# Hat-function stage of the deformable sampling: the work shared between the Vector engine and GpSimd is redistributed

A Trainium2 kernel in raw Bass, reviewed for correctness before it was run.

## The reference

~~~python
import numpy as np
import jax
import jax.numpy as jnp
def _softmax(x, axis=-1):
    return jax.nn.softmax(x, axis=axis)
def _gelu(x):
    return jax.nn.gelu(x, approximate=True)
def _silu(x):
    return jax.nn.silu(x)
def _sigmoid(x):
    return jax.nn.sigmoid(x)
def _layernorm(x, axis=-1, eps=1e-05):
    m = jnp.mean(x, axis=axis, keepdims=True)
    v = jnp.var(x, axis=axis, keepdims=True)
    return (x - m) / jnp.sqrt(v + eps)
def _scatter_add(tgt, idx, src, axis=0):
    return tgt.at[idx].add(src)
def _segment_sum(src, seg, n):
    return jax.ops.segment_sum(src, seg, n)
kernel_name = 'mk_conv_attn_hybrid_d2_conv_nhwc256_r2_672dbb'
def setup_inputs(seed: int=0):
    np.random.seed(seed)
    _w = jnp.asarray
    def _rec_inputs():
        import jax
        import jax.numpy as jnp
        _gk = jax.random.key(seed)
        x = -0.0002928 + 1 * jax.random.normal(jax.random.fold_in(_gk, 1), (4, 32, 32, 128), jnp.float32)
        return x
    x = _rec_inputs()
    def _L0_conv_setup():
        import jax, jax.numpy as jnp
        import numpy as np
        import math
        B, H, W, CIN = (4, 32, 32, 128)
        G, C, K = (8, 32, 9)
        MAX_SCALE = 6.0
        def _dcn_sample(v, deform, weights):
            b_, h_, w_, g_, c_ = v.shape
            ww = jnp.arange(w_, dtype=v.dtype)[None, None, :, None, None]
            hh = jnp.arange(h_, dtype=v.dtype)[None, :, None, None, None]
            px = ww + deform[..., 0]
            py = hh + deform[..., 1]
            x0 = jnp.floor(px)
            y0 = jnp.floor(py)
            wx1 = px - x0
            wx0 = 1.0 - wx1
            wy1 = py - y0
            wy0 = 1.0 - wy1
            bidx = jnp.arange(b_)[:, None, None, None, None]
            gidx = jnp.arange(g_)[None, None, None, :, None]
            def gather(yi, xi):
                valid = ((yi >= 0) & (yi < h_) & (xi >= 0) & (xi < w_)).astype(v.dtype)
                yc = jnp.clip(yi, 0, h_ - 1).astype(jnp.int32)
                xc = jnp.clip(xi, 0, w_ - 1).astype(jnp.int32)
                return v[bidx, yc, xc, gidx] * valid[..., None]
            samp = gather(y0, x0) * (wy0 * wx0)[..., None] + gather(y0, x0 + 1) * (wy0 * wx1)[..., None] + gather(y0 + 1, x0) * (wy1 * wx0)[..., None] + gather(y0 + 1, x0 + 1) * (wy1 * wx1)[..., None]
            return jnp.einsum('bhwgkc,bhwgk->bhwgc', samp, weights)
        key = jax.random.key(seed)
        ks = jax.random.split(key, 10)
        s = 0.02
        x = jax.random.normal(ks[0], (B, H, W, CIN), dtype=jnp.float32)
        v_w = jax.random.normal(ks[1], (CIN, G * C), dtype=jnp.float32) * s
        v_b = jax.random.normal(ks[2], (G * C,), dtype=jnp.float32) * s
        qd_w = jax.random.normal(ks[3], (CIN, G * K * 2), dtype=jnp.float32) * s
        qd_b = jax.random.normal(ks[4], (G * K * 2,), dtype=jnp.float32) * s
        qs_w = jax.random.normal(ks[5], (CIN, G * K), dtype=jnp.float32) * s
        qw_w = jax.random.normal(ks[6], (CIN, G * K), dtype=jnp.float32) * s
        qw_b = jax.random.normal(ks[7], (G * K,), dtype=jnp.float32) * s
        out_w = jax.random.normal(ks[8], (G * C, CIN), dtype=jnp.float32) * s
        out_b = jax.random.normal(ks[9], (CIN,), dtype=jnp.float32) * s
        n = int(math.isqrt(K))
        d = np.linspace(-1.0, 1.0, n, dtype=np.float32)
        gx, gy = np.meshgrid(d, d, indexing='xy')
        prior = jnp.asarray(np.stack([gx, gy], axis=-1).reshape(1, 1, 1, 1, K, 2))
        sc = np.array([(i + 1) / G - 0.0001 for i in range(G)], dtype=np.float32)
        dscale = jnp.asarray(np.log(sc / (1.0 - sc)).reshape(1, 1, 1, G, 1, 1))
        return dict(x=x, v_w=v_w, v_b=v_b, qd_w=qd_w, qd_b=qd_b, qs_w=qs_w, qw_w=qw_w, qw_b=qw_b, out_w=out_w, out_b=out_b, prior=prior, dscale=dscale)
    _L0_conv_all = _L0_conv_setup()
    _L0_conv_in = {k: v for k, v in _L0_conv_all.items() if k in ('v_w', 'v_b', 'qd_w', 'qd_b', 'qs_w', 'qw_w', 'qw_b', 'out_w', 'out_b', 'prior', 'dscale')}
    del _L0_conv_all
    def _L1_attn_setup():
        import jax, jax.numpy as jnp
        import numpy as np
        HEADS, DIM_HEAD = (8, 32)
        BASE_TEMP, EPSILON = (0.5, 1e-06)
        key = jax.random.key(seed)
        ks = jax.random.split(key, 6)
        s = lambda k, sh, fan: jax.random.normal(k, sh, jnp.float32) * fan ** (-0.5)
        return {'x': jax.random.normal(ks[0], (2, 50000, 128), jnp.float32), 'W_x': s(ks[1], (256, 128), 128), 'b_x': jnp.zeros((256,), jnp.float32), 'W_slice': s(ks[2], (32, 32), 32), 'b_slice': jnp.zeros((32,), jnp.float32), 'W_temp': s(ks[3], (1, 32), 32), 'b_temp': jnp.zeros((1,), jnp.float32), 'W_out': s(ks[4], (128, 256), 256), 'b_out': jnp.zeros((128,), jnp.float32)}
    _L1_attn_all = _L1_attn_setup()
    _L1_attn_in = {k: v for k, v in _L1_attn_all.items() if k in ('W_x', 'b_x', 'W_slice', 'b_slice', 'W_temp', 'b_temp', 'W_out', 'b_out')}
    del _L1_attn_all
    def _L1_ffn_setup():
        import jax, jax.numpy as jnp
        import numpy as np
        TOP_K = 2
        LN_EPS = 1e-05
        key = jax.random.key(seed)
        ks = jax.random.split(key, 8)
        B, S, D, E, H = (16, 512, 128, 8, 512)
        x = jax.random.normal(ks[0], (B, S, D), dtype=jnp.float32)
        Wr = jax.random.normal(ks[1], (D, E), dtype=jnp.float32) * 0.1
        br = jnp.zeros((E,), dtype=jnp.float32)
        ln_g = jnp.ones((E, D), dtype=jnp.float32)
        ln_b = jnp.zeros((E, D), dtype=jnp.float32)
        W1 = jax.random.normal(ks[2], (E, D, H), dtype=jnp.float32) * (1.0 / np.sqrt(D))
        b1 = jnp.zeros((E, H), dtype=jnp.float32)
        W2 = jax.random.normal(ks[3], (E, H, D), dtype=jnp.float32) * (1.0 / np.sqrt(H))
        b2 = jnp.zeros((E, D), dtype=jnp.float32)
        return {'x': x, 'Wr': Wr, 'br': br, 'ln_g': ln_g, 'ln_b': ln_b, 'W1': W1, 'b1': b1, 'W2': W2, 'b2': b2}
    _L1_ffn_all = _L1_ffn_setup()
    _L1_ffn_in = {k: v for k, v in _L1_ffn_all.items() if k in ('Wr', 'br', 'ln_g', 'ln_b', 'W1', 'b1', 'W2', 'b2')}
    del _L1_ffn_all
    return {'x': x, 'L0_conv_v_w': _L0_conv_in['v_w'], 'L0_conv_v_b': _L0_conv_in['v_b'], 'L0_conv_qd_w': _L0_conv_in['qd_w'], 'L0_conv_qd_b': _L0_conv_in['qd_b'], 'L0_conv_qs_w': _L0_conv_in['qs_w'], 'L0_conv_qw_w': _L0_conv_in['qw_w'], 'L0_conv_qw_b': _L0_conv_in['qw_b'], 'L0_conv_out_w': _L0_conv_in['out_w'], 'L0_conv_out_b': _L0_conv_in['out_b'], 'L0_conv_prior': _L0_conv_in['prior'], 'L0_conv_dscale': _L0_conv_in['dscale'], 'L1_attn_W_x': _L1_attn_in['W_x'], 'L1_attn_b_x': _L1_attn_in['b_x'], 'L1_attn_W_slice': _L1_attn_in['W_slice'], 'L1_attn_b_slice': _L1_attn_in['b_slice'], 'L1_attn_W_temp': _L1_attn_in['W_temp'], 'L1_attn_b_temp': _L1_attn_in['b_temp'], 'L1_attn_W_out': _L1_attn_in['W_out'], 'L1_attn_b_out': _L1_attn_in['b_out'], 'L1_ffn_Wr': _L1_ffn_in['Wr'], 'L1_ffn_br': _L1_ffn_in['br'], 'L1_ffn_ln_g': _L1_ffn_in['ln_g'], 'L1_ffn_ln_b': _L1_ffn_in['ln_b'], 'L1_ffn_W1': _L1_ffn_in['W1'], 'L1_ffn_b1': _L1_ffn_in['b1'], 'L1_ffn_W2': _L1_ffn_in['W2'], 'L1_ffn_b2': _L1_ffn_in['b2']}
def reference(x, L0_conv_v_w, L0_conv_v_b, L0_conv_qd_w, L0_conv_qd_b, L0_conv_qs_w, L0_conv_qw_w, L0_conv_qw_b, L0_conv_out_w, L0_conv_out_b, L0_conv_prior, L0_conv_dscale, L1_attn_W_x, L1_attn_b_x, L1_attn_W_slice, L1_attn_b_slice, L1_attn_W_temp, L1_attn_b_temp, L1_attn_W_out, L1_attn_b_out, L1_ffn_Wr, L1_ffn_br, L1_ffn_ln_g, L1_ffn_ln_b, L1_ffn_W1, L1_ffn_b1, L1_ffn_W2, L1_ffn_b2):
    import jax
    import jax.numpy as jnp
    def _L0_conv_ref(x, v_w, v_b, qd_w, qd_b, qs_w, qw_w, qw_b, out_w, out_b, prior, dscale):
        import jax, jax.numpy as jnp
        import numpy as np
        import math
        B, H, W, CIN = (4, 32, 32, 128)
        G, C, K = (8, 32, 9)
        MAX_SCALE = 6.0
        def _dcn_sample(v, deform, weights):
            b_, h_, w_, g_, c_ = v.shape
            ww = jnp.arange(w_, dtype=v.dtype)[None, None, :, None, None]
            hh = jnp.arange(h_, dtype=v.dtype)[None, :, None, None, None]
            px = ww + deform[..., 0]
            py = hh + deform[..., 1]
            x0 = jnp.floor(px)
            y0 = jnp.floor(py)
            wx1 = px - x0
            wx0 = 1.0 - wx1
            wy1 = py - y0
            wy0 = 1.0 - wy1
            bidx = jnp.arange(b_)[:, None, None, None, None]
            gidx = jnp.arange(g_)[None, None, None, :, None]
            def gather(yi, xi):
                valid = ((yi >= 0) & (yi < h_) & (xi >= 0) & (xi < w_)).astype(v.dtype)
                yc = jnp.clip(yi, 0, h_ - 1).astype(jnp.int32)
                xc = jnp.clip(xi, 0, w_ - 1).astype(jnp.int32)
                return v[bidx, yc, xc, gidx] * valid[..., None]
            samp = gather(y0, x0) * (wy0 * wx0)[..., None] + gather(y0, x0 + 1) * (wy0 * wx1)[..., None] + gather(y0 + 1, x0) * (wy1 * wx0)[..., None] + gather(y0 + 1, x0 + 1) * (wy1 * wx1)[..., None]
            return jnp.einsum('bhwgkc,bhwgk->bhwgc', samp, weights)
        b_, h_, w_, _ = x.shape
        v = (x @ v_w + v_b).reshape(b_, h_, w_, G, C)
        deform = (x @ qd_w + qd_b).reshape(b_, h_, w_, G, K, 2)
        scale = (x @ qs_w).reshape(b_, h_, w_, G, K, 1) + dscale
        deform = (deform + prior) * jax.nn.sigmoid(scale) * MAX_SCALE
        weights = (x @ qw_w + qw_b).reshape(b_, h_, w_, G, K)
        out = _dcn_sample(v, deform, weights)
        out = out.reshape(b_, h_, w_, G * C)
        return out @ out_w + out_b
    def _L1_attn_ref(x, W_x, b_x, W_slice, b_slice, W_temp, b_temp, W_out, b_out):
        import jax, jax.numpy as jnp
        import numpy as np
        HEADS, DIM_HEAD = (8, 32)
        BASE_TEMP, EPSILON = (0.5, 1e-06)
        B, N, C = x.shape
        H, D = (HEADS, DIM_HEAD)
        x_proj = (x @ W_x.T + b_x).reshape(B, N, H, D).transpose(0, 2, 1, 3)
        adaptive_temp = BASE_TEMP + jnp.clip(x_proj @ W_temp.T + b_temp, -0.4, 0.4)
        log_neg_log_eps = jnp.log(-jnp.log(jnp.float32(EPSILON)))
        slice_logits = x_proj @ W_slice.T + b_slice - log_neg_log_eps
        slice_weights = jax.nn.softmax(slice_logits / adaptive_temp, axis=2)
        slice_norm = slice_weights.sum(axis=2)
        eidetic = jnp.einsum('bhnc,bhng->bhgc', x_proj, slice_weights)
        eidetic = eidetic / (slice_norm + 1e-05)[..., None]
        processed = eidetic
        out_x = jnp.einsum('bhgc,bhng->bhnc', processed, slice_weights)
        out_x = out_x.transpose(0, 2, 1, 3).reshape(B, N, H * D)
        return out_x @ W_out.T + b_out
    def _L1_ffn_ref(x, Wr, br, ln_g, ln_b, W1, b1, W2, b2):
        import jax, jax.numpy as jnp
        import numpy as np
        TOP_K = 2
        LN_EPS = 1e-05
        B, S, D = x.shape
        N = B * S
        xt = x.reshape(N, D)
        logits = xt @ Wr + br
        probs = jax.nn.softmax(logits, axis=-1)
        top_p, top_idx = jax.lax.top_k(probs, TOP_K)
        weights = top_p / top_p.sum(axis=-1, keepdims=True)
        mu = xt.mean(axis=-1, keepdims=True)
        var = ((xt - mu) ** 2).mean(axis=-1, keepdims=True)
        xn = (xt - mu) * jax.lax.rsqrt(var + LN_EPS)
        xe = xn[None, :, :] * ln_g[:, None, :] + ln_b[:, None, :]
        h = jax.nn.gelu(jnp.einsum('end,edh->enh', xe, W1) + b1[:, None, :], approximate=False)
        y = jnp.einsum('enh,ehd->end', h, W2) + b2[:, None, :]
        y_tok = jnp.transpose(y, (1, 0, 2))
        sel = jnp.take_along_axis(y_tok, top_idx[:, :, None], axis=1)
        out = (weights[:, :, None] * sel).sum(axis=1)
        return out.reshape(B, S, D)
    def _gn(v, G=32, eps=1e-05):
        B_, H_, W_, C_ = v.shape
        g = v.reshape(B_, H_, W_, G, C_ // G)
        m = jnp.mean(g, axis=(1, 2, 4), keepdims=True)
        s = jnp.var(g, axis=(1, 2, 4), keepdims=True)
        return ((g - m) / jnp.sqrt(s + eps)).reshape(v.shape)
    def _ln_c(v, eps=1e-06):
        m = jnp.mean(v, axis=-1, keepdims=True)
        s = jnp.var(v, axis=-1, keepdims=True)
        return (v - m) / jnp.sqrt(s + eps)
    def _ln_t(v, eps=1e-05):
        m = jnp.mean(v, axis=-1, keepdims=True)
        s = jnp.var(v, axis=-1, keepdims=True)
        return (v - m) / jnp.sqrt(s + eps)
    def _to_tokens(v):
        B_, H_, W_, C_ = v.shape
        return v.reshape(B_, H_ * W_, C_)
    def _from_tokens(t, like):
        return t.reshape(like.shape)
    x = x + _L0_conv_ref(_gn(x), L0_conv_v_w, L0_conv_v_b, L0_conv_qd_w, L0_conv_qd_b, L0_conv_qs_w, L0_conv_qw_w, L0_conv_qw_b, L0_conv_out_w, L0_conv_out_b, L0_conv_prior, L0_conv_dscale)
    t = _to_tokens(x)
    t = t + _L1_attn_ref(_ln_t(t), L1_attn_W_x, L1_attn_b_x, L1_attn_W_slice, L1_attn_b_slice, L1_attn_W_temp, L1_attn_b_temp, L1_attn_W_out, L1_attn_b_out)
    t = t + _L1_ffn_ref(_ln_t(t), L1_ffn_Wr, L1_ffn_br, L1_ffn_ln_g, L1_ffn_ln_b, L1_ffn_W1, L1_ffn_b1, L1_ffn_W2, L1_ffn_b2)
    x = _from_tokens(t, x)
    return x
_drawn_inputs = setup_inputs
def setup_inputs(seed=0):
    import zlib
    import numpy as np
    out = dict(_drawn_inputs(seed))
    spreads = {'L1_attn_b_x': (0.0, 0.1),
     'L1_attn_b_slice': (0.0, 0.268),
     'L1_attn_b_out': (0.0, 0.1),
     'L1_ffn_br': (0.0, 0.1),
     'L1_ffn_ln_g': (1.0, 0.2),
     'L1_ffn_ln_b': (0.0, 0.1),
     'L1_ffn_b1': (0.0, 0.1),
     'L1_ffn_b2': (0.0, 0.1)}
    factors = {'L0_conv_v_b': 3.277, 'L0_conv_qw_b': 3.586, 'L0_conv_qd_b': 2.731}
    for name, (base, spread) in spreads.items():
        noise = np.random.default_rng([zlib.crc32(name.encode()), seed]).standard_normal(out[name].shape)
        drawn = base * np.exp(spread * noise) if base else spread * noise
        out[name] = jnp.asarray(drawn.astype(out[name].dtype))
    for name, factor in factors.items():
        out[name] = (out[name] * factor).astype(out[name].dtype)
    return out
~~~

## The kernel before

This version passed the check below.

Parts that the change does not touch are left out, as marked.

~~~python
from contextlib import ExitStack
from collections import namedtuple
import concourse.bass as bass
from concourse import mybir
F32 = mybir.dt.float32
I32 = mybir.dt.int32
U32 = mybir.dt.uint32
ALU = mybir.AluOpType
ACT = mybir.ActivationFunctionType
AX = mybir.AxisListType.X
P = 128
B, HH, WW, C = 4, 32, 32, 128
N = HH * WW
NT = N // P
TILES = B * NT
G, GC, K = 8, 32, 9
NI, NA = 2, 4
NU, NV = 2, 2
AK = NA * K
GRID = 32
NJ = 2
BATCHES, SETS = 4, 32
QS = SETS // (2 * NJ)
NQ = 4
IMAGES_GROUPS = B * G
COLS = 4 * G * K
MAX_SCALE = 6.0
GN_GROUP = 4
HG, S, DH = 4, 32, 32
LOG_NEG_LOG_EPS = 2.625792
EPS = 1e-5
E, HID = 8, 512
HJ = HID // P
EJ = E * HJ
HALF = N // 2
UNITS = 2 * E
UT = HALF // P
SLOTS = G * BATCHES
PREP = 10
PREP_PIECES = PREP * (B - 1) + 2
ATTENTION = 18
IMAGE_PIECES = ATTENTION + UNITS + 1
EVENTS = """
# ... lines 44 to 48 left out
rows_even rows_odd values_even values_odd
dx_ready dy_ready x_abs x_ready y_chain y_ready a_summed a_taken out_summed out_copied
projected conv_added
ln_chain ln_stats ln_std ln_recip tile_normalised tn_turned tnT_copied xpT_summed xpT_copied
# ... lines 53 to 62 left out
def conv_attn_moe(nc, t_in, out):
    x_d = t_in["x"].rearrange("b h w c -> (b h w) c").rearrange("(b t p) c -> b p t c", t=NT, p=P)
    out_d = out.rearrange("b h w c -> (b h w) c").rearrange("(b t p) c -> b p t c", t=NT, p=P)
    with ExitStack() as ctx:
        def sb(name, shape, dt=F32):
            return ctx.enter_context(nc.sbuf_tensor(name, shape, dt))
        def sem(name):
            return ctx.enter_context(nc.semaphore(name))
        s = namedtuple("Events", EVENTS.split())(*[sem(n) for n in EVENTS.split()])
        rows_loaded = (s.rows_even, s.rows_odd)
        values_loaded = (s.values_even, s.values_odd)
        rows_dram = nc.dram_tensor("position_rows", [B, P, G * NQ * P], F32, kind="Internal").ap()
        values_dram = nc.dram_tensor("group_values", [B, G, N, GC], F32, kind="Internal").ap()
# ... lines 76 to 112 left out
        third = sb("third", [P, 2])
        grid = sb("grid", [P, GRID])
        expert_no = sb("expert_no", [P, E])
        x_tok = sb("x_tok", [P, TILES, C])
        rp = sb("rp", [P, 2, NQ, P])
        vd = sb("vd", [P, 2, GRID, GC])
        hatx = sb("hatx", [P, 2, SETS, GRID])
        haty = sb("haty", [P, SETS, GRID])
        ysb = sb("ysb", [P, 2, SETS, NU, GRID])
        xsb = sb("xsb", [P, 2, SETS, GRID, NV])
        asb = sb("asb", [P, GRID, NI, 2 * BATCHES, QS * NV])
        osp = sb("osp", [P, NT, P])
        REGION = 12288
# ... lines 126 to 147 left out
        pos_i = early[:, 4 * G * K:6 * G * K].bitcast(I32).rearrange("p (d n) -> p d n", d=2)
        grid_i = early[:, 6 * G * K:6 * G * K + GRID].bitcast(I32)
        at[0] = 0
        tn_tok = part(NT * C).rearrange("p (t c) -> p t c", t=NT)
# ... lines 152 to 196 left out
        ps = ctx.enter_context(nc.psum_tensor("ps", [P, 8, 512], F32))
# ... lines 198 to 208 left out
        def _(sp):
# ... lines 210 to 212 left out
            def bc(ap, n, rows=P):
                return ap.rearrange("(o n) -> o n", o=1).broadcast_to([rows, n])
            def load_conv_weights():
                nk = G * K
# ... lines 217 to 230 left out
            def load_other_weights():
                load(wx_raw, t_in["L1_attn_W_x"].rearrange("(h p) c -> p h c", p=P))
                load(wout_raw, t_in["L1_attn_W_out"])
                for h in range(HG):
                    load(ws_raw[h * S:(h + 1) * S, :].rearrange("p (j d) -> p j d", j=HG),
                         t_in["L1_attn_W_slice"].rearrange("g (o d) -> g o d", o=1).broadcast_to([S, HG, DH]))
                load(lng, t_in["L1_ffn_ln_g"])
                load(lnb, t_in["L1_ffn_ln_b"])
# ... lines 239 to 260 left out
            def load_group(ig):
# ... lines 262 to 265 left out
                if ig >= 2:
                    sp.wait_ge(s.dx_ready, BATCHES * (ig - 1))
                    sp.wait_ge(s.dy_ready, BATCHES * (ig - 1))
                    sp.wait_ge(s.y_ready, NU * BATCHES * (ig - 1))
                sp.dma_start(rp[:, ig % 2, :, :].rearrange("p q n -> p (q n)"),
                             rows_dram[b][:, g * NQ * P:(g + 1) * NQ * P]).then_inc(rows_loaded[ig % 2], 16)
                if ig >= 2:
                    sp.wait_ge(s.out_summed, ig - 1)
                for j in range(4):
                    sp.dma_start(vd[j * GRID:(j + 1) * GRID, ig % 2, :, :].rearrange("p x c -> p (x c)"),
                                 values_dram[b][g].rearrange("(y x) c -> y (x c)", x=GRID))\
                      .then_inc(values_loaded[ig % 2], 16)
            def store_image(b):
# ... lines 279 to 296 left out
                                store_values(1 + k // PREP)
                            if k % PREP == PREP - 1 and k // PREP < B - 1:
                                store_rows(1 + k // PREP)
                if b >= 2 and g == 2:
                    store_image(b - 2)
            store_image(B - 2)
            store_image(B - 1)
            sp.wait_ge(s.image_stored, 16 * B)
        @block.gpsimd
        def _(pl):
            pl.memset(ident[:, :], 0.0).then_inc(s.constants_made, 1)
            pl.memset(gn_avg[:, :], 1.0 / GN_GROUP).then_inc(s.constants_made, 1)
            pl.memset(head_mask[:, :], 1.0).then_inc(s.constants_made, 1)
            pl.memset(head_pick[:, :], 0.0).then_inc(s.constants_made, 1)
            pl.iota(pos_i.rearrange("p d (t k) -> p (d t) k", t=NT), pattern=[[0, 2], [P, NT], [0, K]], base=0,
                    channel_multiplier=1).then_inc(s.constants_made, 1)
            pl.iota(row_i[:, :], pattern=[[0, 2]], base=0, channel_multiplier=1).then_inc(s.constants_made, 1)
            pl.iota(grid_i, pattern=[[1, GRID]], base=0, channel_multiplier=0).then_inc(s.constants_made, 1)
            pl.memset(turn_in, 0.0).then_inc(s.constants_made, 1)
            pl.wait_ge(s.constants_made, 8)
            pl.affine_select(out=ident[:, :], in_=ident[:, :], compare_op=ALU.not_equal, fill=1.0, base=0,
                             pattern=[[-1, P]], channel_multiplier=1).then_inc(s.constants_made, 1)
            def block_diagonal(m, size, done):
                v = m[:, :].rearrange("p (a c) -> p a c", c=size)
                pl.affine_select(out=v, in_=v, compare_op=ALU.is_ge, fill=0.0, base=0,
                                 pattern=[[-size, P // size], [0, size]], channel_multiplier=1)\
                  .then_inc(s.constants_made, 1)
                pl.wait_ge(s.constants_made, done + 1)
                pl.affine_select(out=v, in_=v, compare_op=ALU.is_ge, fill=0.0, base=size - 1,
                                 pattern=[[size, P // size], [0, size]], channel_multiplier=-1)\
                  .then_inc(s.constants_made, 1)
            block_diagonal(gn_avg, GN_GROUP, 9)
            block_diagonal(head_mask, DH, 11)
            for q in range(4):
                if q:
                    pl.wait_ge(s.constants_made, 13 + q)
                v = head_pick[:, :].rearrange("p (j g) -> p j g", g=S)
                pl.affine_select(out=v, in_=v, compare_op=ALU.not_equal, fill=1.0, base=-32 * q,
                                 pattern=[[-S // HG, HG], [0, S]], channel_multiplier=1).then_inc(s.constants_made, 1)
            pl.wait_ge(s.small_constants, 9)
            on_grid = grid[:, :].rearrange("p (o q) -> p o q", o=1).broadcast_to([P, SETS, GRID])
            for n in range(IMAGES_GROUPS * BATCHES):
                ig, beta = n // BATCHES, n % BATCHES
                at_d = lambda d: rp[:, ig % 2, d, beta * SETS:(beta + 1) * SETS]\
                    .rearrange("p (s o) -> p s o", o=1).broadcast_to([P, SETS, GRID])
                if beta == 0:
                    pl.wait_ge(rows_loaded[ig % 2], 16 * (ig // 2 + 1))
                if n >= 2:
                    pl.wait_ge(s.x_ready, 2 * (n - 1))
                pl.tensor_tensor(hatx[:, n % 2, :, :], on_grid, at_d(0), ALU.subtract).then_inc(s.dx_ready, 1)
                if n:
                    pl.wait_ge(s.y_chain, 2 * n - 1)
                pl.tensor_tensor(haty[:, :, :], on_grid, at_d(1), ALU.subtract).then_inc(s.dy_ready, 1)
        @block.tensor
        def _(pe):
            pe.wait_ge(s.constants_made, 17)
            def prepare(b, step):
                if step == 0:
                    pe.wait_ge(s.x_first_loaded if b == 0 else s.x_rest_loaded, 16 if b == 0 else 16 * (B - 1))
                    if b:
                        pe.wait_ge(s.rows_copied, G * b)
                    for t in range(NT):
                        last = pe.transpose(pcol(4, t), x_tok[:, b * NT + t, :], ident[:, :])
                    last.then_inc(s.x_transposed, 1)
                elif step == 1:
                    pe.wait_ge(s.channel_stats, b + 1)
                    pe.matmul(ps[:, 6, 0:1], gn_avg[:, :], gn_mv[:, 0:1], start=True, stop=True)\
                      .then_inc(s.group_mean, 1)
                elif step == 2:
                    pe.wait_ge(s.spread, b + 1)
                    pe.matmul(ps[:, 6, 1:2], gn_avg[:, :], gn_spread[:, :], start=True, stop=True)\
                      .then_inc(s.group_var, 1)
                elif step < 7:
                    if step == 3:
                        pe.wait_ge(s.normalised, b + 1)
                        pe.wait_ge(s.conv_consts, 3)
                    for t in (2 * step - 6, 2 * step - 5):
                        if t >= 2:
                            pe.wait_ge(s.columns_biased, NT * b + t - 1)
                        xn = xnorm[:, t * P:(t + 1) * P]
                        pe.matmul(ps[:, 4 + 2 * (t % 2), 0:COLS], xn, wq[:, :], start=True, stop=True)
                        pe.matmul(ps[:, 5 + 2 * (t % 2), 0:G * GC], xn, wv[:, :], start=True, stop=True)\
                          .then_inc(s.columns_summed, 1)
                elif step >= 8:
                    pe.wait_ge(s.positions_ready, b + 1)
                    for g in range(4 * (step - 8), 4 * (step - 7)):
                        if g >= 4:
                            pe.wait_ge(s.rows_copied, G * b + g - 3)
                        for q in range(NQ):
                            last = pe.transpose(ps[:, 4 + g % 4, q * P:(q + 1) * P], turn_in[:, g, q, :], ident[:, :])
                        last.then_inc(s.rows_turned, 1)
            def turn_weights():
# ... lines 389 to 403 left out
            def products(n, pair):
                for q in range(QS):
                    for j in range(NJ):
                        col = (pair * QS + q) * NJ + j
                        for i in range(NI):
                            rows = slice(64 * i, 64 * i + AK)
                            o = ps[64 * j:64 * j + 64, 2 * pair + i, :].rearrange("p (x m) -> p x m", x=GRID)
                            last = pe.matmul(o[:, :, NV * q:NV * q + NV],
                                             ysb[rows, n % 2, col, :, :].rearrange("p u y -> p (u y)"),
                                             xsb[rows, n % 2, col, :, :], start=True, stop=True,
                                             skip_group_check=True)
                last.then_inc(s.a_summed, 1)
            def contract(ig):
                pe.wait_ge(values_loaded[ig % 2], 16 * 4 * (ig // 2 + 1))
                pe.wait_ge(s.a_taken, 2 * BATCHES * (ig + 1))
                xs = GRID // 4
                for k in range(xs):
                    for j in range(4):
# ... lines 422 to 575 left out
            for n in range(IMAGES_GROUPS * BATCHES):
                ig, beta = n // BATCHES, n % BATCHES
                pe.wait_ge(s.x_ready, 2 * (n + 1))
                pe.wait_ge(s.y_ready, NU * (n + 1))
                if beta:
                    pe.wait_ge(s.a_taken, 2 * n - 1)
                elif ig:
                    pe.wait_ge(s.out_copied, 4 * (ig - 1) + 2)
                products(n, 0)
                if beta:
                    pe.wait_ge(s.a_taken, 2 * n)
                elif ig:
# ... lines 588 to 590 left out
                side(ig // G, n % SLOTS)
                if beta == BATCHES - 1:
                    contract(ig)
            project(IMAGES_GROUPS - 1)
# ... lines 595 to 597 left out
        def _(act):
            act.wait_ge(s.small_constants, 9)
            def prepare(b, step):
                if step == 2:
# ... lines 602 to 624 left out
            def x_hats(n):
                act.wait_ge(s.dx_ready, n + 1)
                d = hatx[:, n % 2, :, :]
                act.activation(d, d, ACT.Abs).then_inc(s.x_abs, 1)
                act.wait_ge(s.x_abs, n + 1)
                if n >= 2:
                    act.wait_ge(s.a_summed, 2 * (n - 1))
                for a in range(NV):
                    act.activation(xsb[:, n % 2, :, :, a], d, ACT.Relu, bias=pick[:, a:a + 1], scale=-1.0)\
                       .then_inc(s.x_ready, 1)
            def spread_out(ig):
                act.wait_ge(s.out_summed, ig + 1)
                act.wait_ge(s.projected, ig)
                for j in range(4):
                    act.activation(osp.rearrange("p (i u v) n -> p i u v n", u=NU, v=NV)
                                   [:, :, j % 2, :, (j // 2) * 64:(j // 2 + 1) * 64],
                                   ps[:, j, 0:256].rearrange("p (i s v) -> p i v s", i=NI, v=NV),
# ... lines 642 to 722 left out
            for n in range(IMAGES_GROUPS * BATCHES):
                ig, beta = n // BATCHES, n % BATCHES
                if n + 1 < IMAGES_GROUPS * BATCHES:
                    x_hats(n + 1)
                side(ig // G, n % SLOTS)
                if beta == BATCHES - 1:
                    spread_out(ig)
            for k in range(IMAGE_PIECES):
                piece(B - 1, k)
        @block.vector
        def _(dve):
            def chain(sem, ins, value):
                ins.then_inc(sem, 1)
                dve.wait_ge(sem, value)
            def small_constants():
                dve.memset(eps_col[:, :], EPS).then_inc(s.small_constants, 1)
                dve.wait_ge(s.constants_made, 17)
                dve.tensor_copy(expert_no[:, :], grid_i[:, 0:E]).then_inc(s.small_constants, 1)
                dve.tensor_copy(grid[:, :], grid_i[:, :]).then_inc(s.small_constants, 1)
                dve.tensor_scalar(row_i[:, 1:2], row_i[:, 0:1], 63, None, ALU.bitwise_and)
                dve.tensor_scalar(pos_i[:, 0, :], pos_i[:, 0, :], WW - 1, None, ALU.bitwise_and)
                chain(s.small_constants, dve.tensor_scalar(pos_i[:, 1, :], pos_i[:, 1, :], 5, None,
                                                           ALU.logical_shift_right), 4)
                dve.tensor_copy(row_f[:, :], row_i[:, 1:2])
                chain(s.small_constants, dve.tensor_copy(pos[:, :, :], pos_i[:, :, :]), 5)
                dve.tensor_scalar(third[:, 0:1], row_f[:, :], float(2 * K), None, ALU.is_ge)
                chain(s.small_constants, dve.tensor_scalar(third[:, 1:2], row_f[:, :], float(3 * K), None, ALU.is_ge), 6)
                chain(s.small_constants, dve.tensor_tensor(third[:, 0:1], third[:, 1:2], third[:, 0:1], ALU.subtract), 7)
                chain(s.small_constants, dve.scalar_tensor_tensor(pick[:, 1:2], row_f[:, :], float(K), third[:, 0:1],
                                                                  ALU.is_ge, ALU.add), 8)
                dve.tensor_scalar(pick[:, 0:1], pick[:, 1:2], -1.0, 1.0, ALU.mult, ALU.add)\
                   .then_inc(s.small_constants, 1)
            def conv_constants():
                nk = G * K
# ... lines 757 to 759 left out
                for d in range(2):
                    last = dve.tensor_tensor(
                        qbias[:, d * nk:(d + 1) * nk].rearrange("p (g k) -> p g k", g=G),
                        bd_raw.rearrange("p (g k d) -> p d g k", g=G, d=2)[:, d, :, :],
                        prior_b[:, :, d].rearrange("p (o k) -> p o k", o=1).broadcast_to([P, G, K]), ALU.add)
                last.then_inc(s.conv_consts, 1)
                chain(s.conv_consts, dve.tensor_copy(
                    qbias[:, 2 * nk:3 * nk].rearrange("p (g k) -> p g k", g=G),
                    dscale_b[:, :].rearrange("p (g o) -> p g o", o=1).broadcast_to([P, G, K])), 3)
            def prepare(b, step):
                if step == 0:
# ... lines 771 to 778 left out
                    dve.tensor_tensor(image(b), image(b), outb_b[:, :].rearrange("p (o c) -> p o c", o=1)
                                      .broadcast_to([P, NT, C]), ALU.add).then_inc(s.out_bias_added, 1)
                elif step == 1:
                    dve.wait_ge(s.group_mean, b + 1)
                    dve.tensor_copy(gn_mean[:, :], ps[:, 6, 0:1]).then_inc(s.gn_chain, 1)
                    dve.wait_ge(s.channel_stats, b + 1)
                    chain(s.gn_chain, dve.tensor_tensor(gn_diff[:, :], gn_mv[:, 0:1], ps[:, 6, 0:1], ALU.subtract),
                          4 * b + 3)
                    dve.scalar_tensor_tensor(gn_spread[:, :], gn_diff[:, :], gn_diff[:, :], gn_mv[:, 1:2],
                                             ALU.mult, ALU.add).then_inc(s.spread, 1)
                elif step == 2:
                    dve.wait_ge(s.group_std, b + 1)
                    chain(s.gn_chain, dve.reciprocal(gn_r[:, :], gn_std[:, :]), 4 * b + 4)
                    dve.tensor_scalar(xnorm, two(4), gn_mean[:, :], gn_r[:, :], ALU.subtract, ALU.mult)\
                       .then_inc(s.normalised, 1)
                elif step < 7:
# ... lines 795 to 799 left out
                        dve.tensor_tensor(q_all[:, :, :, t // NA, t % NA, :],
                                          ps[:, 4 + 2 * (t % 2), 0:COLS].rearrange("p (q g k) -> p q g k", q=4, g=G),
                                          qbias[:, :].rearrange("p (q g k) -> p q g k", q=4, g=G), ALU.add)
                        dve.tensor_tensor(v_sb[:, t, :], ps[:, 5 + 2 * (t % 2), 0:G * GC], vbias[:, :], ALU.add)\
                           .then_inc(s.columns_biased, 1)
                elif step == 7:
                    nq = COLS * NT // 4
                    q2 = q_flat[:, 0:2 * nq].rearrange("p (d n) -> p d n", d=2)
                    dve.wait_ge(s.sigmoid_done, b + 1)
                    chain(s.position_chain, dve.scalar_tensor_tensor(
                        q2, q2, MAX_SCALE,
                        q_flat[:, 2 * nq:3 * nq].rearrange("p (o n) -> p o n", o=1).broadcast_to([P, 2, nq]),
                        ALU.mult, ALU.mult), 2 * b + 1)
                    for d in range(2):
                        v = q_flat[:, d * nq:(d + 1) * nq].rearrange("p (g m) -> p g m", g=G)
                        last = dve.tensor_tensor(v, v, pos[:, d, :].rearrange("p (o m) -> p o m", o=1)
                                                 .broadcast_to([P, G, NT * K]), ALU.add)
                    chain(s.position_chain, last, 2 * b + 2)
                    part_of = lambda q: q_all[:, q, :, :, :, :].rearrange("p g i a k -> p g i (a k)")
                    turned = lambda q: turn_in[:, :, q, :].rearrange("p g (i n) -> p g i n", i=NI)[:, :, :, 0:AK]
                    for d in range(2):
                        dve.tensor_scalar(turned(d), part_of(d), -2.0, WW + 1.0, ALU.max, ALU.min)
                    for u in range(NU):
                        half = slice(u * NV * K, (u + 1) * NV * K)
                        last = dve.tensor_scalar(turned(2 + u)[:, :, :, half], part_of(3)[:, :, :, half], -1.0, None,
                                                 ALU.mult)
                    last.then_inc(s.positions_ready, 1)
            def turn_weights():
                dve.wait_ge(s.weights_turned, 1)
                dve.tensor_tensor(ws_bd[:, :], ps[:, 5, 0:P], head_mask[:, :], ALU.mult)
                dve.wait_ge(s.weights_loaded, 16 * loads["rest"])
                dve.tensor_scalar(wt_bd[:, :], head_mask[:, :], wt_col[:, :], None, ALU.mult)
                dve.tensor_scalar(bslice_col[:, :], bslice_raw[:, :], -LOG_NEG_LOG_EPS, None, ALU.add)
            def sum_ffn_bias():
                dve.wait_ge(s.ffn_bias_summed, 1)
                dve.tensor_tensor(b1_col[:, :], ps[:, 7, 0:EJ], b1_turned[:, :], ALU.add)
                for e in range(E):
                    last = dve.tensor_scalar(w1[:, e, :], w1[:, e, :], lngT[:, e:e + 1], None, ALU.mult)
                last.then_inc(s.setup_done, 1)
            def y_hats(n):
                ig, beta = n // BATCHES, n % BATCHES
                dve.wait_ge(s.dy_ready, n + 1)
                if n >= 2:
                    dve.wait_ge(s.a_summed, 2 * (n - 1))
                d = ysb[:, n % 2, :, 0, :]
                chain(s.y_chain, dve.tensor_scalar(d.bitcast(I32), haty[:, :, :].bitcast(I32), 0x7FFFFFFF, None,
                                                   ALU.bitwise_and), 2 * n + 1)
                chain(s.y_chain, dve.tensor_scalar(d, d, 1.0, 0.0, ALU.subtract, ALU.min), 2 * n + 2)
                for u in (1, 0):
                    if u == 0:
                        dve.wait_ge(s.y_ready, NU * n + 1)
                    dve.tensor_tensor(ysb[:, n % 2, :, u, :], d,
                                      rp[:, ig % 2, 2 + u, beta * SETS:(beta + 1) * SETS]
                                      .rearrange("p (s o) -> p s o", o=1).broadcast_to([P, SETS, GRID]),
                                      ALU.mult).then_inc(s.y_ready, 1)
            def take(n, pair):
                ig, beta = n // BATCHES, n % BATCHES
                dve.wait_ge(s.a_summed, 2 * n + pair + 1)
                if beta == 0:
                    dve.wait_ge(s.out_summed, ig)
                dve.tensor_copy(asb[:, :, :, 2 * beta + pair, :].rearrange("p x i m -> p i x m"),
                                ps[:, 2 * pair:2 * pair + 2, :].rearrange("p i (x m) -> p i x m", x=GRID))\
                   .then_inc(s.a_taken, 1)
            def conv_add(ig):
                b = ig // G
                dve.wait_ge(s.projected, ig + 1)
                dve.wait_ge(s.conv_added, ig)
                dve.wait_ge(s.out_bias_added, B if b else 1)
                dve.tensor_tensor(image(b), image(b), two(2).rearrange("p (t c) -> p t c", t=NT), ALU.add)\
                   .then_inc(s.conv_added, 1)
            def attend(b, k):
                img = image(b)
                one = lambda t: x_tok[:, b * NT + t, :]
                if k == 0:
                    dve.wait_ge(s.conv_added, G * (b + 1))
                    own_wait(dve)
                    for t in range(NT):
                        last = dve.bn_stats(f_stats[:, t, :], one(t))
                    chain(s.ln_chain, last, b + 1)
                    own_wait(dve)
                    for t in range(NT):
                        last = dve.bn_aggr(f_mv[:, t, :], f_stats[:, t, :])
                    last.then_inc(s.ln_stats, 1)
                elif k == 1:
                    dve.wait_ge(s.values_stored, 16 * G * B)
                    dve.wait_ge(s.rows_stored, 16 * B)
                    dve.wait_ge(s.ln_std, b + 1)
                    chain(s.ln_recip, dve.reciprocal(f_r[:, :], f_sd[:, :]), b + 1)
                    for t in range(NT):
                        last = dve.tensor_scalar(tn_tok[:, t, :], one(t), f_mv[:, t, 0:1], f_r[:, t:t + 1],
                                                 ALU.subtract, ALU.mult)
                    last.then_inc(s.tile_normalised, 1)
                elif k == 3:
                    dve.wait_ge(s.tile_normalised, b + 1)
                    dve.tensor_tensor(img, img, boutb_b[:, :].rearrange("p (o c) -> p o c", o=1)
                                      .broadcast_to([P, NT, C]), ALU.add).then_inc(s.bout_added, 1)
                elif k == 4:
                    dve.wait_ge(s.temps_summed, b + 1)
# ... lines 898 to 904 left out
                elif k in (6, 7):
                    for i in (2 * k - 12, 2 * k - 11):
                        h, c = i // 2, i % 2
                        dve.wait_ge(s.logits_biased, 4 * b + i + 1)
                        half = eT[:, h, c * 512:(c + 1) * 512]
                        dve.tensor_tensor(half, half, ps[:, 5 + 2 * c, :], ALU.mult).then_inc(s.logits_done, 1)
                    dve.wait_ge(s.logits_done, 4 * b + 2 * h + 2)
                    chain(s.max_chain, dve.tensor_reduce(a_max[:, h:h + 1], eT[:, h, :], AX, ALU.max), 2 * b + h + 1)
                    dve.tensor_scalar(a_nmax[:, h:h + 1], a_max[:, h:h + 1], -1.0, None, ALU.mult)\
                       .then_inc(s.max_done, 1)
                elif k == 9:
                    dve.wait_ge(s.exp_done, 2 * b + 2)
                    chain(s.norm_chain, dve.reciprocal(a_rs[:, :], a_sum[:, :]), 5 * b + 1)
                    chain(s.norm_chain, dve.tensor_tensor(a_norm[:, :], a_sum[:, :], a_rs[:, :], ALU.mult), 5 * b + 2)
                    chain(s.norm_chain, dve.tensor_scalar(a_norm[:, :], a_norm[:, :], 1e-5, None, ALU.add), 5 * b + 3)
                    chain(s.norm_chain, dve.reciprocal(a_rn[:, :], a_norm[:, :]), 5 * b + 4)
                    chain(s.norm_chain, dve.tensor_tensor(a_sc[:, :], a_rs[:, :], a_rn[:, :], ALU.mult), 5 * b + 5)
                    dve.tensor_tensor(a_sc[:, :], a_sc[:, :], a_rs[:, :], ALU.mult).then_inc(s.scale_done, 1)
                elif k == 10:
                    dve.wait_ge(s.slice_sums, b + 1)
                    dve.tensor_tensor(bdE, ps[:, 4, 0:256].rearrange("p (h n) -> p h n", h=2),
                                      head_mask[:, :].rearrange("p (o n) -> p o n", o=1).broadcast_to([P, 2, P]),
                                      ALU.mult).then_inc(s.bdE_done, 1)
                elif k == 12:
                    dve.wait_ge(s.attn_out, b + 1)
# ... lines 930 to 941 left out
                elif k == 13:
                    dve.wait_ge(s.en_std1, b + 1)
                    chain(s.en_chain, dve.reciprocal(norms[:, :, 1], f_sd[:, :]), 4 * b + 2)
                    for t in range(NT):
                        last = dve.tensor_scalar(tn_tok[:, t, :], one(t), norms[:, t, 0:1], norms[:, t, 1:2],
                                                 ALU.subtract, ALU.mult)
                    chain(s.en_chain, last, 4 * b + 3)
                    own_wait(dve)
# ... lines 950 to 956 left out
                elif k == 14:
                    dve.wait_ge(s.en_std2, b + 1)
                    chain(s.en_ready, dve.reciprocal(norms[:, :, 3], f_sd[:, :]), b + 1)
                    for t in range(NT):
                        last = dve.tensor_scalar(xn_tok[:, t, :], tn_tok[:, t, :], norms[:, t, 2:3], norms[:, t, 3:4],
                                                 ALU.subtract, ALU.mult)
                    last.then_inc(s.xn_ready, 1)
                elif k == 15:
# ... lines 965 to 969 left out
            def add_bias_x(b, half):
                dve.wait_ge(s.xp_summed, 2 * b + half + 1)
                bank = 4 + 2 * half
                dve.tensor_tensor(xp_tok[:, 4 * half:4 * half + 4, :], two(bank).rearrange("p (t c) -> p t c", t=4),
                                  bx_b[:, :].rearrange("p (o c) -> p o c", o=1).broadcast_to([P, 4, 256]),
                                  ALU.add).then_inc(s.xp_copied, 1)
            def pick_experts(b):
                RC = 2 * NT + 2
                dve.wait_ge(s.router_summed, b + 1)
                chain(s.router_chain, dve.tensor_tensor(
                    rl[:, :, :], ps[:, 6, 0:NT * E].rearrange("p (t e) -> p t e", e=E),
                    br_b[:, :].rearrange("p (o e) -> p o e", o=1).broadcast_to([P, NT, E]), ALU.add), RC * b + 1)
                own_wait(dve)
                for t in range(NT):
# ... lines 984 to 986 left out
                for t in range(NT):
                    dve.max_index(top_i[:, t, :], top_v[:, t, :], rl[:, t, :]).then_inc(s.router_chain, 1)
                dve.tensor_tensor(g_d[:, :], top_v[:, :, 1], top_v[:, :, 0], ALU.subtract)\
                   .then_inc(s.router_chain, 1)
                dve.wait_ge(s.router_chain, RC * b + 1 + 2 * NT)
# ... lines 992 to 994 left out
                chain(s.gate_chain, dve.reciprocal(g_w1[:, :], g_den[:, :]), 5 * b + 2)
                chain(s.gate_chain, dve.tensor_tensor(g_w2[:, :], g_w1[:, :], g_e[:, :], ALU.mult), 5 * b + 3)
                experts_8 = expert_no[:, :].rearrange("p (o e) -> p o e", o=1).broadcast_to([P, NT, E])
                wide = lambda a: a.rearrange("p (t o) -> p t o", o=1).broadcast_to([P, NT, E])
                dve.tensor_tensor(gate[:, :, :], experts_8, wide(top_f[:, :, 0]), ALU.is_equal)
                chain(s.gate_chain, dve.tensor_tensor(gate2[:, :, :], experts_8, wide(top_f[:, :, 1]),
                                                      ALU.is_equal), 5 * b + 4)
                dve.tensor_tensor(gate[:, :, :], gate[:, :, :], wide(g_w1[:, :]), ALU.mult)
                chain(s.gate_chain, dve.tensor_tensor(gate2[:, :, :], gate2[:, :, :], wide(g_w2[:, :]), ALU.mult),
                      5 * b + 5)
                dve.tensor_tensor(gate[:, :, :], gate[:, :, :], gate2[:, :, :], ALU.add).then_inc(s.gate_done, 1)
            def add_expert(b, i):
                u, c, e = UNITS * b + i, i // E, i % E
                if i == 0:
                    dve.wait_ge(s.gate_done, b + 1)
                    dve.wait_ge(s.b2_added, b + 1)
                dve.wait_ge(s.expert_summed, u + 1)
                for t in range(UT):
                    m, tt = u * UT + t, c * UT + t
                    if e:
                        dve.wait_ge(s.expert_added, m - UT + 1)
                    x1 = x_tok[:, b * NT + tt, :]
                    dve.scalar_tensor_tensor(x1, ps[:, 6 + i % 2, t * P:(t + 1) * P], gate[:, tt, e:e + 1], x1,
                                             ALU.mult, ALU.add).then_inc(s.expert_added, 1)
            def piece(b, k):
                if k < ATTENTION:
                    attend(b, k)
                elif k > ATTENTION:
                    add_expert(b, k - ATTENTION - 1)
            def side(b, slot):
                for k in pieces(b, slot):
                    if b:
                        piece(b - 1, k)
                    elif k < PREP * (B - 1):
                        prepare(1 + k // PREP, k % PREP)
                    elif k == PREP_PIECES - 2:
                        turn_weights()
                    else:
                        sum_ffn_bias()
            small_constants()
            conv_constants()
            for step in range(PREP):
                prepare(0, step)
            y_hats(0)
            for n in range(IMAGES_GROUPS * BATCHES):
                ig, beta = n // BATCHES, n % BATCHES
                if n + 1 < IMAGES_GROUPS * BATCHES:
                    y_hats(n + 1)
                take(n, 0)
                if beta == 0 and ig:
                    conv_add(ig - 1)
                take(n, 1)
                side(ig // G, n % SLOTS)
            conv_add(IMAGES_GROUPS - 1)
            for k in range(IMAGE_PIECES):
                piece(B - 1, k)
def kernel(**inputs):
    import numpy as _np
    import concourse.bacc as _bacc
    from concourse import mybir as _mybir
    from concourse.bass_utils import run_bass_kernel_spmd as _run
    nc = _bacc.Bacc("TRN2", target_bir_lowering=False, num_devices=1)
    arrays, aps = {}, {}
    for name, value in inputs.items():
        a = _np.ascontiguousarray(value)
        arrays[f"in_{name}"] = a
        aps[name] = nc.dram_tensor(f"in_{name}", a.shape, _mybir.dt.from_np(a.dtype), kind="ExternalInput").ap()
    shape = arrays["in_x"].shape
    out = nc.dram_tensor("out_0", shape, _mybir.dt.float32, kind="ExternalOutput").ap()
    conv_attn_moe(nc, aps, out)
    r = _run(nc, [arrays], core_ids=[0])
    return r.results[0]["out_0"]
~~~

## The change

The change swaps two halves of the interpolation-weight stage between engines. The Vector engine now forms the x and y distances to the grid itself, so the y distance reaches its absolute value and clamp with no hop to another engine. GpSimd takes the clamped y hat and multiplies it by the two point-weight rows into `ysb`. The semaphores keep their names and counts; only the engines that raise and await them move.

~~~diff
--- before.py
+++ after.py
@@ -332,22 +332,21 @@
                     pl.wait_ge(s.constants_made, 13 + q)
                 v = head_pick[:, :].rearrange("p (j g) -> p j g", g=S)
                 pl.affine_select(out=v, in_=v, compare_op=ALU.not_equal, fill=1.0, base=-32 * q,
                                  pattern=[[-S // HG, HG], [0, S]], channel_multiplier=1).then_inc(s.constants_made, 1)
-            pl.wait_ge(s.small_constants, 9)
-            on_grid = grid[:, :].rearrange("p (o q) -> p o q", o=1).broadcast_to([P, SETS, GRID])
             for n in range(IMAGES_GROUPS * BATCHES):
                 ig, beta = n // BATCHES, n % BATCHES
-                at_d = lambda d: rp[:, ig % 2, d, beta * SETS:(beta + 1) * SETS]\
-                    .rearrange("p (s o) -> p s o", o=1).broadcast_to([P, SETS, GRID])
                 if beta == 0:
                     pl.wait_ge(rows_loaded[ig % 2], 16 * (ig // 2 + 1))
-                if n >= 2:
-                    pl.wait_ge(s.x_ready, 2 * (n - 1))
-                pl.tensor_tensor(hatx[:, n % 2, :, :], on_grid, at_d(0), ALU.subtract).then_inc(s.dx_ready, 1)
-                if n:
-                    pl.wait_ge(s.y_chain, 2 * n - 1)
-                pl.tensor_tensor(haty[:, :, :], on_grid, at_d(1), ALU.subtract).then_inc(s.dy_ready, 1)
+                pl.wait_ge(s.y_chain, 2 * n + 2)
+                d = ysb[:, n % 2, :, 0, :]
+                for u in (1, 0):
+                    if u == 0:
+                        pl.wait_ge(s.y_ready, NU * n + 1)
+                    pl.tensor_tensor(ysb[:, n % 2, :, u, :], d,
+                                     rp[:, ig % 2, 2 + u, beta * SETS:(beta + 1) * SETS]
+                                     .rearrange("p (s o) -> p s o", o=1).broadcast_to([P, SETS, GRID]),
+                                     ALU.mult).then_inc(s.y_ready, 1)
         @block.tensor
         def _(pe):
             pe.wait_ge(s.constants_made, 17)
             def prepare(b, step):
@@ -835,24 +834,25 @@
                 dve.tensor_tensor(b1_col[:, :], ps[:, 7, 0:EJ], b1_turned[:, :], ALU.add)
                 for e in range(E):
                     last = dve.tensor_scalar(w1[:, e, :], w1[:, e, :], lngT[:, e:e + 1], None, ALU.mult)
                 last.then_inc(s.setup_done, 1)
-            def y_hats(n):
+            def distances(n):
                 ig, beta = n // BATCHES, n % BATCHES
-                dve.wait_ge(s.dy_ready, n + 1)
+                on_grid = grid[:, :].rearrange("p (o q) -> p o q", o=1).broadcast_to([P, SETS, GRID])
+                at_d = lambda d: rp[:, ig % 2, d, beta * SETS:(beta + 1) * SETS]\
+                    .rearrange("p (s o) -> p s o", o=1).broadcast_to([P, SETS, GRID])
+                if beta == 0:
+                    dve.wait_ge(rows_loaded[ig % 2], 16 * (ig // 2 + 1))
+                if n >= 2:
+                    dve.wait_ge(s.x_ready, 2 * (n - 1))
+                dve.tensor_tensor(hatx[:, n % 2, :, :], on_grid, at_d(0), ALU.subtract).then_inc(s.dx_ready, 1)
+                chain(s.dy_ready, dve.tensor_tensor(haty[:, :, :], on_grid, at_d(1), ALU.subtract), n + 1)
                 if n >= 2:
                     dve.wait_ge(s.a_summed, 2 * (n - 1))
                 d = ysb[:, n % 2, :, 0, :]
                 chain(s.y_chain, dve.tensor_scalar(d.bitcast(I32), haty[:, :, :].bitcast(I32), 0x7FFFFFFF, None,
                                                    ALU.bitwise_and), 2 * n + 1)
                 chain(s.y_chain, dve.tensor_scalar(d, d, 1.0, 0.0, ALU.subtract, ALU.min), 2 * n + 2)
-                for u in (1, 0):
-                    if u == 0:
-                        dve.wait_ge(s.y_ready, NU * n + 1)
-                    dve.tensor_tensor(ysb[:, n % 2, :, u, :], d,
-                                      rp[:, ig % 2, 2 + u, beta * SETS:(beta + 1) * SETS]
-                                      .rearrange("p (s o) -> p s o", o=1).broadcast_to([P, SETS, GRID]),
-                                      ALU.mult).then_inc(s.y_ready, 1)
             def take(n, pair):
                 ig, beta = n // BATCHES, n % BATCHES
                 dve.wait_ge(s.a_summed, 2 * n + pair + 1)
                 if beta == 0:
@@ -1034,13 +1034,13 @@
             small_constants()
             conv_constants()
             for step in range(PREP):
                 prepare(0, step)
-            y_hats(0)
+            distances(0)
             for n in range(IMAGES_GROUPS * BATCHES):
                 ig, beta = n // BATCHES, n % BATCHES
                 if n + 1 < IMAGES_GROUPS * BATCHES:
-                    y_hats(n + 1)
+                    distances(n + 1)
                 take(n, 0)
                 if beta == 0 and ig:
                     conv_add(ig - 1)
                 take(n, 1)
~~~

## The check

The check is the build for the chip, then a run in the instruction-level simulator with its race detector on. The run must end, and the outputs must be finite and agree with the reference within bounds. The ways it can end:

A. it passes
B. a data race: two accesses to the same memory (SBUF, PSUM or DRAM) that nothing orders, a PSUM bank conflict among them
C. a semaphore race: a wait that different increments can meet, or an increment or clear that is not ordered with a wait and can change what the wait sees
D. deadlock or hang: instructions wait on each other for ever, whether the build finds the cycle, the simulator stops, or the run times out
E. NaN or inf turns up in an output or on the way
F. wrong values: finite, but they differ from the reference by more than the check allows
G. a read of memory that was never written or still holds another tile's data, or an access out of bounds
H. the build refuses the kernel: no space, an operand or instruction that the hardware rules do not allow, or a check of the builder such as low-precision accumulation
I. the chip stops the program with an error

## The review, before the run

**`haty`, one buffer.** It is now written and read only on the Vector engine. The write is `chain(s.dy_ready, ..., n + 1)`, with one increment per trip, so the `bitwise_and` reads landed data. The next trip overwrites it after `chain(s.y_chain, ..., 2 * n + 1)` has confirmed that read. Dropping GpSimd's old wait `2 * n - 1` is therefore safe.

**`hatx`, two buffers.** The writer is the Vector engine, apart from ScalarE's own in-place `ACT.Abs`. The reader is ScalarE, which waits on `dx_ready, n + 1`. Before trip n writes, the Vector engine waits on `x_ready, 2 * (n - 1)`. ScalarE raises two per trip, so that value means trip n-2 is finished, and that trip used the same half.

**`ysb`, slot u=0.** The Vector engine writes it twice, each write chained. GpSimd starts after `y_chain, 2 * n + 2`, the exact total after trip n.
- GpSimd's u=1 product reads `d`.
- Its u=0 product overwrites `d` in place only after `y_ready, NU * n + 1`, which is 2n from earlier trips plus this u=1.
- The matmuls wait for `NU * (n + 1)`.

**`ysb` reuse.** The Vector engine waits on `a_summed, 2 * (n - 1)` before writing half n%2, so the products of n-2 are done. Those products waited on GpSimd's `y_ready`, so GpSimd's own accesses for n-2 are ordered as well. GpSimd has no `a_summed` wait before writing u=1, but its `y_chain` wait comes after the Vector engine's, so the order carries over.

**`rp`.** Both engines now wait on `rows_loaded[ig % 2]` for `16 * (ig // 2 + 1)` at beta 0. Planes 0 and 1 are read by the Vector engine, planes 2 and 3 by GpSimd. The reload waits for `dx_ready` and `dy_ready` at 4(ig-1) and `y_ready` at 8(ig-1). Those are the totals through group ig-2, so every reader is covered. The next DMA on that semaphore cannot be issued before both waits have passed.

**`grid`.** GpSimd no longer reads it, so losing `small_constants, 9` there does no harm. The Vector engine wrote `grid` itself as increment 3 and later waited for 4 and above.

**Semaphore counts.** Over 128 trips `dx_ready` and `dy_ready` reach 128, and `y_chain` and `y_ready` reach 256, as before. Each is raised by one engine only. `y_ready` moves wholly to GpSimd. Consecutive increments can be in flight there, u=0 of n-1 and u=1 of n, resting on in-order completion. The passing version already relied on that for GpSimd's `dx_ready`.

**GpSimd core ordering.** The Trainium skill's GPSIMD Engine Reference warns that one core may read stale partitions another core wrote. These products are elementwise on the same partitions, and the one in-place hazard has a wait.

**Deadlock.** This deserves the least trust. GpSimd used to produce `dx` somewhat ahead of the Vector engine. Now ScalarE's `x_hats(n + 1)` needs `distances(n + 1)`, which follows the Vector engine's `side(n - 1)`. A cycle would need a Vector piece in slot n-1 to wait on a ScalarE piece in slot n.
- The visible waits point the other way: `ln_std`, `exp_done`, `en_std1` and `group_std` are consumed in the producing step or later, and `add_expert` lags by one piece. Part of the ScalarE code is not shown.
- `distances(n + 1)` waits on x hats of n-1 and products of n-1. Those need `take(n - 2, ...)`, the y hats of n-1 and earlier group hand-offs, all issued earlier.
- At a group's start, `conv_add(ig - 1)` needs `spread_out(ig - 1)`. ScalarE runs that before the x hats of 4ig+1, so it does not need the later distance.
- The Vector engine's dependence on `rows_loaded` and `x_ready` existed before, through `dy_ready`.

**Shapes and rules.** All operands are fp32 `[P, SETS, GRID]` in SBUF, starting at partition 0. GpSimd touches no PSUM. It already ran `tensor_tensor` with a step-0 broadcast input.

**Numerics.** The operations and fp32 precision are the same. The negative clamp still meets the weights negated in `prepare`. No new location is read unwritten.

Chances: A 91%, B 3%, C 2%, D 2%, E 0.3%, F 0.7%, G 0.3%, H 0.6%, I 0.1%.

Forecast: A

## The result

The version passed the check. It also gave the right result on a Trainium2 chip.

## Which parts matter

Each of these was run through the same check:

- the change without its part at lines 336 to 349 (from `pl.wait_ge(s.small_constants, 9)`) of the kernel before: failed with a data race ("RaceCondition: Single-core race (core 0) / WRITE(hatx) without proper synchronization with prior op WRITE(hatx) which is DVE instruction #50, but this WRITE is only synchronized with DVE instructions through #49. / Prior Instruction I-18619 : DVE TensorTensor wait:S[rows_even]>=16 out=[dt.float32@hatx_set:[[2048, 128], [1, 1024]]] in=[dt.float32@grid_set:[[32, 128], [0, 32], [1, 32]], dt.float32@rp_set:[[1024, 128], [1, 32], [0, 32]]] op=AluOpType.subtract  update:S[dx_ready]++1")
- the change without its part at lines 848 to 854 (from `for u in (1, 0):`) of the kernel before: failed with a data race ("RaceCondition: Single-core race (core 0) / WRITE(ysb) without proper synchronization with prior op WRITE(ysb) which is DVE instruction #54, but this WRITE is only synchronized with DVE instructions through #53. / Prior Instruction I-18628 : DVE TensorTensor wait:S[y_chain]>=2 out=[dt.float32@ysb_set+32:[[4096, 128], [64, 32], [1, 32]]] in=[dt.float32@ysb_set:[[4096, 128], [64, 32], [1, 32]], dt.float32@rp_set+384:[[1024, 128], [1, 32], [0, 32]]] op=AluOpType.mult  update:S[y_ready]++1")

## Why

The change swaps work between two engines, so it holds only if each buffer keeps one writer at a time and each semaphore keeps its totals.

**One producer per product.** The two runs with a part left out decide this. When GpSimd keeps its old code, both engines write `hatx`. The check reports a race against the Vector engine's subtract waiting on `rows_even` at 16. That value at beta 0 belongs to group 0, so it is trip 0.

When the Vector engine keeps its `for u in (1, 0):` loop, both engines write the products into `ysb`. The prior instruction waits on `y_chain` at 2, again trip 0. It reads `rp` at offset 384, plane 3, so it is the u=1 product.

The numbers fit the code. `distances` issues two subtracts, the mask and the clamp: #50 to #53 if #50 is the `hatx` write. The retained product is then #54. The later write is ordered only through #53, which is what `pl.wait_ge(s.y_chain, 2 * n + 2)` gives GpSimd. The report does not name the second engine, but GpSimd is the only other writer of that data in the code shown.

**The handoff of the clamped hat.** `y_chain` rises twice per trip, so `2 * n + 2` is met only after the clamp of trip n. A wait one lower would let GpSimd read unclamped values (not run).

**The in-place product.** The u=1 product reads slot 0, and the u=0 product then overwrites it. `pl.wait_ge(s.y_ready, NU * n + 1)` stands between them. The value is 2n from earlier trips plus this u=1. GpSimd has issued no other increments of `y_ready` by then.

**`haty`, a single buffer.** It is now local to the Vector engine. The subtract is chained on `dy_ready` to n + 1, and the mask that reads it is chained on `y_chain` to `2 * n + 1`. The chain is needed: the Trainium skill's VectorE page says that program order on that engine does not make a read after a write safe. Dropping it was not run.

**Reuse of the halves.** Before rewriting half n%2 of `ysb`, the Vector engine waits for `a_summed` at `2 * (n - 1)`, both product pairs of trip n-2. The matmuls of that trip waited for `NU * (n + 1)` in their own n, so GpSimd was finished with that half too. `hatx` is guarded by `x_ready` at `2 * (n - 1)`.

**`rp`.** Its readers changed engines, and the reload guard still counts them all: `dx_ready` and `dy_ready` at 4(ig-1), `y_ready` at 8(ig-1), the totals through group ig-2.

**Progress.** `distances(n + 1)` comes in code order after the Vector engine's `side(n - 1)` and before `take(n, 0)`. Its waits on other engines concern trips up to n-1 and the row load. The complete run ended, which also covers side work in lines left out.

The evidence does not settle each wait by itself. Both partial runs fail on trip 0 from duplicate writers. Neither shows the later consequence: in the first no engine raises `y_ready`, and in the second it would rise four times per trip.

## On a chip

The chip run shown gave the right result, which shows no fault but does not prove every ordering. One point to check by reading is GpSimd's eight cores: the Trainium skill's GPSIMD page says consecutive instructions there are no barrier between cores. The code keeps both products on the same partitions and puts a semaphore wait between them; the effect on speed is not shown by anything above.

## The review in hindsight

The forecast was right. The deciding step was the slot u=0 paragraph: it took `y_chain, 2 * n + 2` as "the exact total after trip n" and then found the `y_ready` wait before the in-place product. The second partial run points to the same boundary, since ordering that reaches only the clamp cannot cover a product on the Vector engine.

The reuse argument was also sound. It carried the `a_summed` wait from the Vector engine to GpSimd through the `y_chain` wait, instead of treating GpSimd's missing wait as a hole.

Deadlock was named the place of least trust, partly because some ScalarE code is not printed. That was a fair reserve, and the complete run closed it. The review did not say outright that the removals are as necessary as the additions; its line that each semaphore "is raised by one engine only" touches the point for the semaphores, and "The writer is the Vector engine" does so for `hatx`. No real flaw stands out.

## What to carry to other kernels

When work moves from one engine to another, check the removal and the addition as a pair. Both partial runs here failed with a race because two engines wrote the same data with nothing to order the writes.

For the new consumer, find the increment raised by the producer's last write of the data in that trip, or by a later compute instruction of that engine, and check that the wait requires that total; stopping one instruction short of that write leaves it unordered. On the engine that now both writes and reads a buffer, keep a completion wait between the two, because program order on the Vector engine does not supply it.
